# A change to a kernel

A Trainium2 kernel in raw Bass. Each change is traced through the code before it is run; then its result is given, and at the end why.

## The inputs

From the reference program:

~~~python
kernel_name = 'mk_cond_resid_d4_seqx_r8_13f0e5'
~~~

The reference program's inputs, by name, type and shape:

~~~text
x: float32 [64, 32, 512]
itok_B_2_6: int32 [64]
itok_B_0_15: int32 [64]
itok_B_0_7: int32 [64]
L0_cond_W_gate: float32 [1376, 512]
L0_cond_W_up: float32 [1376, 512]
L0_cond_W_down: float32 [512, 1376]
L0_cond_A_gate: float32 [1, 16, 16, 512]
L0_cond_B_gate: float32 [1, 16, 1376, 16]
L0_cond_A_up: float32 [1, 16, 16, 512]
L0_cond_B_up: float32 [1, 16, 1376, 16]
L0_cond_A_down: float32 [1, 16, 16, 1376]
L0_cond_B_down: float32 [1, 16, 512, 16]
L1_cond_weights: float32 [16, 32, 32]
L2_cond_W: float32 [512, 512]
L2_cond_Wr: float32 [8, 512]
L2_cond_A: float32 [8, 16, 512]
L2_cond_B: float32 [8, 512, 16]
L3_cond_weights: float32 [16, 32, 32]
~~~

## The kernel

This version passes the check below. Parts that the changes do not touch are left out, as marked.

~~~python
from contextlib import ExitStack
import numpy as np
import concourse.bass as bass
from concourse import mybir
F32 = mybir.dt.float32
F32R = mybir.dt.float32r
I32 = mybir.dt.int32
U32 = mybir.dt.uint32
ALU = mybir.AluOpType
ACT = mybir.ActivationFunctionType
AX_X = mybir.AxisListType.X
P = 128
BATCHES, CH, H = 64, 32, 512
F = 1376
RANK = 16
ADAPTERS = 16
CONDS = 16
EXPERTS = 8
LORA_SCALE = 0.5
LANG_BIAS = 5.0
SCALING = 2.0
ROWS = BATCHES * CH
HC = H // P
NT = ROWS // P
TB = P // CH
TR = TB * RANK
FC = -(-F // P)
CHUNKS = [(1024, F), (0, 512), (512, 1024)]
NC = len(CHUNKS)
STEPS = NT * NC
AW = 2 * TR
GATE0 = CHUNKS[0][1] - CHUNKS[0][0]
GATE0_PITCH = AW + GATE0 + AW
HALF = H // 2
AD_HALF = TR // 2
D_COLS = HALF + AD_HALF
A_GU = HC * 2 * RANK
A_WORDS = A_GU + FC * RANK
W13_FIRST = 8
BD = 6
H_HALF = EXPERTS * RANK // 2
L2_WIDTH = (HALF + H_HALF, HALF + H_HALF + EXPERTS)
L2_COLS = sum(L2_WIDTH)
def cw(f):
    return min(P, F - f * P)
def width(n):
    return CHUNKS[n][1] - CHUNKS[n][0]
def pieces_of(n):
    return range(CHUNKS[n][0] // P, -(-CHUNKS[n][1] // P))
CONST_COLS = {}
def const_array():
    p = np.arange(P)
    blocks = {
        "ident": np.eye(P),
        "scale_ch": LORA_SCALE * (p[:, None] // CH == np.arange(TB)[None, :]),
        "is_rank": p[:, None] // RANK % TB == np.arange(TB)[None, :],
        "is_ch": p[:, None] // CH == np.arange(TB)[None, :],
        "row_rank": (p % RANK)[:, None],
        "row_ch": (p % CH)[:, None],
        "row": p[:, None],
        "iota": np.broadcast_to(np.arange(EXPERTS), (P, EXPERTS)),
# ... lines 62 to 67 left out
CONSTS = const_array()
ORDER = [(0, 0), (0, 1), (1, 0), (0, 2), (1, 1), (1, 2)] + [(i, n) for i in range(2, NT) for n in range(NC)]
FREE = 6
def step_of(i, n):
    return ORDER.index((i, n))
def slot(s):
    return (0, 1, 2, 0, 1, 0)[s] if s < FREE else (s + 1) % 2
def slot_before(s):
    return max((k for k in range(s) if slot(k) == slot(s)), default=None)
def down_no(s):
    i, n = ORDER[s]
    return i * NC + n
def gu_done(i):
    return step_of(i, NC - 1) + 1
def x_pieces(i):
    return [(0, HC // 2), (HC // 2, HC)] if i == 0 else [(0, HC)]
def wgu_items(n, m):
    return [("wgu", n, m, c) for c in range(HC)]
def wd_items(n):
    return [("wd", f) for f in pieces_of(n)]
def first_items():
    w = wgu_items(0, 0)
    return [("x", 0, 0), w[0], w[1], ("x", 0, 1), w[2], w[3]] + wgu_items(0, 1) + [("x", 1, 0)]
def plain_loads(s):
    if s < 0:
        return (first_items() + wgu_items(1, 0) + wgu_items(1, 1) + wgu_items(2, 0) + wd_items(0) + wgu_items(2, 1)
                + wd_items(1) + wd_items(2))
    if s == 4:
        return [("x", 2, 0)]
    i, n = ORDER[s]
    return [("x", i + 1, 0)] if n == 0 and 2 <= i < NT - 1 else []
def a_items(i):
    return [("a", i, b) for b in range(TB)]
def gathers(s):
    if s < FREE:
        return {-1: a_items(0) + [("b", 0), ("b", 1)] + a_items(1),
                0: [("b", 2)],
                1: [("b", 3)],
                2: [("bd", 0), ("b", 4)],
                3: [("b", 5)] + a_items(2),
                4: [("b", 6)],
                5: [("bd", 1)]}[s]
    i, n = ORDER[s]
    out = []
    if s + 1 < STEPS:
        out.append(("b", s + 1))
    if n < 2 and i + 1 < NT:
        out += [("a", i + 1, b) for b in range(n * TB // 2, (n + 1) * TB // 2)]
    if n == 2:
        out.append(("bd", i))
    if 0 <= s - W13_FIRST < NT:
        out.append(("w13", s - W13_FIRST))
    return out
def lane_jobs(s):
    if s <= FREE:
        w2u = wgu_items(2, 1)
        return {-1: first_items() + [("at", 0)],
                0: wgu_items(1, 0) + [("tm", 0), ("b", 0), ("t", 0)] + wgu_items(1, 1) + [("b", 1), ("gate", 0)],
                1: [("at", 1)] + wgu_items(2, 0) + [("gate", 1), ("tm", 1), ("adt", 0), w2u[0], ("t", 1)] + w2u[1:],
                2: [("b", 2), ("adt", 1)] + wd_items(0) + [("act", 0), ("b", 3), ("gate", 2)],
                3: [("gate", 3)] + wd_items(1) + [("act", 1), ("b", 4)],
                4: [("gate", 4), ("bd", 0)] + wd_items(2) + [("act", 2), ("b", 5), ("x", 2, 0)],
                5: [("tdm", 0), ("td", 0), ("act", 3), ("x1", 0), ("at", 2), ("gate", 5), ("b", 6)],
                6: [("act", 4), ("tm", 2), ("act", 5), ("t", 2), ("adt", 2), ("bd", 1), ("tdm", 1), ("gate", 6),
                    ("b", 7)]}[s]
    i, n = divmod(s, NC)
    jobs = []
    if n == 0:
        if i < NT:
            jobs.append(("tm", i))
        jobs.append(("act", s - 1))
        if i < NT:
            jobs += [("t", i), ("bd", i - 1), ("tdm", i - 1), ("gate", s), ("b", s + 1)]
        else:
            jobs += [("bd", i - 1), ("tdm", i - 1), ("td", i - 1), ("x1", i - 1)]
    elif n == 1:
        jobs += [("td", i - 1), ("act", s - 1), ("x1", i - 1)]
        if i + 1 < NT:
            jobs.append(("x", i + 1, 0))
        jobs += [("gate", s), ("b", s + 1)]
    else:
        jobs.append(("act", s - 1))
        if i + 1 < NT:
            jobs.append(("at", i + 1))
        jobs.append(("gate", s))
        if i + 1 < NT:
            jobs += [("b", s + 1), ("adt", i + 1)]
    return jobs
NO_SPLIT = ("gate", "tm", "tdm", "x1")
def bass_conditioned_residual_chain(nc, x_t, x_rows, it_lora, it_cond, it_lang, wgu, wd, a_all, b_d,
                                    w13, w2ra_t, b2, consts, *rest):
    b_gu, (out,) = rest[:NC], rest[NC:]
    splits = [j for s in range(-1, STEPS + 1) for j in lane_jobs(s) if j[0] not in NO_SPLIT]
    split_no = {j: n + 1 for n, j in enumerate(splits)}
    with ExitStack() as ctx:
        def sb(name, shape, dt=F32, stack=ctx):
            return stack.enter_context(nc.sbuf_tensor(name, [P, *shape], dt))
        def ps(name, shape, stack=ctx):
            return stack.enter_context(nc.psum_tensor(name, [P, *shape], F32))
        def sb_raw(name, shape, stack=ctx):
            with nc.sbuf_tensor(name + "_raw", [P, *shape], F32) as raw:
                pass
            return sb(name, shape, F32R, stack), raw
        def sem(name):
            return ctx.enter_context(nc.semaphore(name))
        const_sb = sb("const_sb", [CONSTS.shape[1]])
        itok = sb("itok", [3, BATCHES], I32)
        sel = sb("sel", [3, NT])
        warm = sb("warm", [1])
        idx_batch = sb("idx_batch", [BATCHES], U32)
        idx_rank = sb("idx_rank", [NT], U32)
        idx_ch = sb("idx_ch", [NT], U32)
        w13_raw = sb("w13_raw", [NT, 2 * CH])
        x_scratch = nc.dram_tensor("x_after_l0", [ROWS, H], F32, kind="Internal").ap()
        def const(name):
            a, b = CONST_COLS[name]
            return const_sb[:, a:b]
        ident = const("ident")
        mem_a = ExitStack()
        a_raw = sb("a_raw", [TB, A_WORDS], F32, mem_a)
        xt0, xt0_raw = sb_raw("xt0", [2, HC, P], mem_a)
        wg0_sb, wg0_raw = sb_raw("wg0_sb", [2, HC, GATE0_PITCH], mem_a)
        wu0_sb, wu0_raw = sb_raw("wu0_sb", [2, HC, GATE0], mem_a)
        w1_sb, w1_raw = sb_raw("w1_sb", [2, 2, HC, width(1)], mem_a)
        w2_sb, w2_raw = sb_raw("w2_sb", [2, 2, HC, width(2)], mem_a)
        xt1, xt1_raw = sb_raw("xt1", [2, HC, P], mem_a)
        xt, xt_raw = (xt0, xt1), (xt0_raw, xt1_raw)
        wd_sb, wd_raw = sb_raw("wd_sb", [FC, 2, 2, AD_HALF + HALF + AD_HALF], mem_a)
        act = sb("act", [2, H], F32, mem_a)
        with nc.sbuf_tensor("a_raw1", [P, TB, A_WORDS], F32) as a_raw1:
            pass
        act_hl = sb("act_hl", [2, 2, HC, P], F32R, mem_a)
        b_sel, b_raw = sb_raw("b_sel", [2, 2, 2 * H], mem_a)
        t_m = sb("t_m", [2, 2, TR], F32, mem_a)
        t_hl = sb("t_hl", [2, 2, P], F32R, mem_a)
        picked = t_m[:, 0, 0, :]
        td = sb("td", [2, TR], F32, mem_a)
        td_hl = sb("td_hl", [P], F32R, mem_a)
        bd_hl, bd_hl_raw = sb_raw("bd_hl", [2, H], mem_a)
        x_res = sb("x_res", [2, H], F32, mem_a)
        mem_a.close()
        banks_a = ExitStack()
        gu_ps = {i: [ps(f"gu_ps{i}_{m}", [H], banks_a) for m in range(2)] for i in (1, 0)}
        down_ps = ps("down_ps", [2, H], banks_a)
        act_t = ps("act_t", [HC, P], banks_a)
        t_ps = ps("t_ps", [HC, P], banks_a)
        banks_a.close()
        x1 = sb("x1", [2, H])
        route = sb("route", [2, 64])
        w2ra_hl, w2ra_raw = sb_raw("w2ra_hl", [2, HC, L2_COLS])
        x2 = sb("x2", [3, H])
        bd_raw = sb("bd_raw", [2, 2, P])
        lang5 = sb("lang5", [NT, EXPERTS])
        order = sb("order", [2, EXPERTS], U32)
        x1_hl = sb("x1_hl", [2, 2, H], F32R)
        bd13_hl = sb("bd13_hl", [BD, 2, 2, P], F32R)
        b2_hl, b2_raw = sb_raw("b2_hl", [2, H])
        hg = sb("hg", [2, P])
        hgt_hl = sb("hgt_hl", [2, 2, P], F32R)
        x2t_hl = sb("x2t_hl", [2, 2, HC, P], F32R)
        x3 = sb("x3", [3, H])
        x3_hl = sb("x3_hl", [2, 2, H], F32R)
        y = sb("y", [2, H])
        l1_ps = ps("l1_ps", [H])
        x2t_ps = ps("x2t_ps", [HC, P])
        l2_ps = [ps(f"l2_ps{i}", [2, H]) for i in range(2)]
        hgt_ps = ps("hgt_ps", [H])
        l3_ps = ps("l3_ps", [H])
        def pieces(t):
            return [(0, H)] if t < NT - 1 else [(0, HALF), (HALF, H)]
        def l3_of(t, n):
            a, b = pieces(t)[n]
            return (l3_ps if t < NT - 1 else (l1_ps, hgt_ps)[n])[:, a:b]
        def halves(v, a, b):
            return v[:, a:b].rearrange("p (j n) -> p j n", n=HALF)
        def base_of(t, a, b):
            return l2_ps[t % 2][:, a // HALF:b // HALF, 0:HALF]
        def logits_of(t):
            at = L2_WIDTH[0]
            return l2_ps[t % 2][:, 1, at:at + EXPERTS]
        def h_of(t):
            return l2_ps[t % 2][:, :, HALF:HALF + H_HALF].rearrange("p j (e r) -> p j e r", r=RANK)
# ... lines 250 to 264 left out
        s_tm = sem("s_tm")
        s_tt = sem("s_tt")
        s_gu = sem("s_gu")
        s_silu = sem("s_silu")
        s_mul = sem("s_mul")
        s_actt = sem("s_actt")
        s_hi = sem("s_hi")
        s_lo = sem("s_lo")
        s_d = sem("s_d")
        s_tdm = sem("s_tdm")
        s_tdt = sem("s_tdt")
        s_dl = sem("s_dl")
        s_x1 = sem("s_x1")
        s_w = [sem(f"s_w{c}") for c in range(HC + 1)]
        s_w13 = sem("s_w13")
        s_x1in = [sem(f"s_x1in{i}") for i in range(2)]
        s_whi = sem("s_whi")
        s_wlo = sem("s_wlo")
        s_lang = sem("s_lang")
        s_bd = sem("s_bd")
        s_bdhi = sem("s_bdhi")
        s_bdlo = sem("s_bdlo")
        s_x1hi = sem("s_x1hi")
        s_x1lo = sem("s_x1lo")
        s_l1 = sem("s_l1")
        s_x2 = sem("s_x2")
        s_x2t = sem("s_x2t")
        s_x2thi = sem("s_x2thi")
        s_x2tlo = sem("s_x2tlo")
# ... lines 294 to 305 left out
        s_x3lo = sem("s_x3lo")
        s_l3 = sem("s_l3")
        s_y = sem("s_y")
        s_out = [sem(f"s_out{i}") for i in range(2)]
# ... lines 310 to 317 left out
        def gate_moving(i, n, c):
            if n or i < 2:
                return wgu_parts(n, 0, c)[1:]
            at = i % 2 * AW
            return [wg0_sb[:, part, c, at:at + AW + GATE0] for part in range(2)]
        def a_slot(i):
            return slice(0, AW) if i % 2 == 0 else slice(AW + GATE0, GATE0_PITCH)
        def bank(s, m):
            return gu_ps[slot(s)][m][:] if slot(s) < 2 else down_ps[:, m, :]
        def gate_of(s):
            i, n = ORDER[s]
            at = AW if n == 0 and i % 2 == 0 else 0
            return bank(s, 0)[:, at:at + width(n)]
        def up_of(s):
            return bank(s, 1)[:, 0:width(ORDER[s][1])]
        def t_of(i):
            at = 0 if i % 2 == 0 else GATE0
            return bank(step_of(i, 0), 0)[:, at:at + AW]
        def act_of(s):
            w = width(ORDER[s][1])
            return act[:, slot(s), 0:w] if slot(s) < 2 else x_res[:, 1, 0:w]
        def base_cols(i):
            at = (1 - i % 2) * AD_HALF
            return down_ps[:, :, at:at + HALF]
        def td_of(i):
            at = i % 2 * HALF
            return down_ps[:, :, at:at + AD_HALF]
# ... lines 345 to 375 left out
        def a_of(job):
            kind, i = job
            raw = a_raw1 if i == 1 else a_raw
            if kind == "at":
                return [(raw[:, :, 0:A_GU].rearrange("p b (c w) -> p c b w", c=HC),
                         *[wg0_sb[:, part, :, a_slot(i)].rearrange("p c (b w) -> p c b w", b=TB)
                           for part in range(2)])]
            out = []
            for half in range(2):
                first = half * TB // 2
                cols = slice(0, AD_HALF) if i % 2 == 0 else slice(AD_HALF + HALF, 2 * AD_HALF + HALF)
                out.append((raw[:, first:first + TB // 2, A_GU:].rearrange("p b (c r) -> p c b r", r=RANK),
                            *[wd_sb[:, :, part, half, cols].rearrange("p c (b r) -> p c b r", r=RANK)
                              for part in range(2)]))
            return out
        def w2_parts(n):
            if n < HC:
                return w2ra_raw[:, 1, n, :], w2ra_hl[:, 0, n, :], w2ra_hl[:, 1, n, :]
            return b2_raw[:, 1, :], b2_hl[:, 0, :], b2_hl[:, 1, :]
        def s_lo_of(job):
            return split_no[job]
        def chunk_done(n):
            return STEPS - NC + n + 1
        block = ctx.enter_context(nc.Block())
        @block.sync
        def _(sp):
            def store_tile(i):
                sp.wait_ge(s_x1, i + 1)
                sp.dma_start(x_scratch[i * P:(i + 1) * P, :], x_res[:, i % 2, :]).then_inc(s_xout[i % 2], 16)
            def load(it):
                kind = it[0]
# ... lines 407 to 411 left out
                elif kind == "wd":
                    src = wd[it[1] * P:it[1] * P + cw(it[1]), :].rearrange("p (j n) -> p j n", n=HALF)
                else:
                    _, i, h = it
                    if i >= 2:
                        sp.wait_ge(s_gu, gu_done(i - 2))
                    a, b = x_pieces(i)[h]
                    src = x_t[:, i, a * P:b * P].rearrange("p (c n) -> p c n", n=P)
                sp.dma_start(dst, src).then_inc(landing(it)[0], 16)
            def load_tile(t):
                sp.wait_ge(s_xout[t % 2], 16 * (t // 2 + 1))
                if t >= 2:
                    sp.wait_ge(s_x2, t - 1)
                sp.dma_start(x1[:, t % 2, :], x_scratch[t * P:(t + 1) * P, :]).then_inc(s_x1in[t % 2], 16)
            sp.dma_start(const_sb[:], consts).then_inc(s_const, 16)
            for s in range(-1, STEPS):
                for it in plain_loads(s):
                    load(it)
                if s == 0:
                    sp.dma_start(itok[:, 1, :], it_cond.partition_broadcast(P)).then_inc(s_const2, 16)
                    sp.dma_start(itok[:, 2, :], it_lang.partition_broadcast(P)).then_inc(s_const2, 16)
                if s == STEPS - 3:
                    sp.wait_ge(s_lo, s_lo_of(("adt", NT - 1)))
                    load_tile(0)
                    load_tile(1)
                if s == STEPS - 2:
                    sp.wait_ge(s_gu, chunk_done(0))
                    for c in range(HC):
                        sp.dma_start(w2_parts(c)[0], w2ra_t[c * P:(c + 1) * P, :]).then_inc(s_w[c], 16)
                if s == STEPS - 1:
                    sp.wait_ge(s_gu, chunk_done(1))
                    sp.dma_start(w2_parts(HC)[0], b2).then_inc(s_w[HC], 16)
                if s == 4:
                    sp.dma_start(x_res[:, 0, :], x_rows[0:P, :]).then_inc(s_xin[0], 16)
                if s == 5:
                    store_tile(0)
                    sp.wait_ge(s_actt, down_no(2) + 1)
                    sp.dma_start(x_res[:, 1, :], x_rows[P:2 * P, :]).then_inc(s_xin[1], 16)
                if s >= FREE:
                    i, n = ORDER[s]
                    if n == 1:
                        store_tile(i - 1)
                    if n == 2:
                        sp.wait_ge(s_xout[i % 2], 16 * (i // 2))
                        sp.dma_start(x_res[:, i % 2, :], x_rows[i * P:(i + 1) * P, :]).then_inc(s_xin[i % 2], 16)
            load_tile(2)
            load_tile(3)
            store_tile(NT - 1)
            for t in range(4, NT + 5):
                if t < NT:
                    load_tile(t)
                if t >= 5:
                    u = t - 5
                    for n, (a, b) in enumerate(pieces(u)):
                        sp.wait_ge(s_y, u + n + 1)
                        sp.dma_start(out[u * P:(u + 1) * P, a:b], y[:, u % 2, a:b]).then_inc(s_out[u % 2], 16)
            for i in range(2):
                sp.wait_ge(s_out[i], 16 * sum(len(pieces(t)) for t in range(i, NT, 2)))
        @block.gpsimd
        def _(pool):
            def gather(dst, table, idx, s):
                nc.gpsimd.indirect_dma_start(
                    out=dst, out_offset=None, in_=table,
                    in_offset=bass.IndirectOffsetOnAxis(ap=idx, axis=0)).then_inc(s, 16)
            def gather_item(it):
                kind = it[0]
                if kind == "a":
                    _, i, b = it
                    if b == 0 and i == 0:
                        pool.wait_ge(s_idx, IDX_BATCH)
                    elif b == 0 and i >= 2:
                        pool.wait_ge(s_lo, s_lo_of(("adt", 0 if i == 2 else i - 1)))
                    at = i * TB + b
                    dst, landed = (a_raw1, s_a1_in) if i == 1 else (a_raw, s_a_in)
                    gather(dst[:, b, :], a_all, idx_batch[:, at:at + 1], landed)
                elif kind == "b":
                    s = it[1]
                    if s == 0:
                        pool.wait_ge(s_idx, IDX_RANK)
                    if s >= 2:
                        pool.wait_ge(s_gu, s - 1)
                    i, n = ORDER[s]
                    gather(parts(it)[0], b_gu[n], idx_rank[:, i:i + 1], landing(it)[0])
                elif kind == "bd":
                    i = it[1]
                    if i >= 1:
                        pool.wait_ge(s_dl, i)
                    gather(parts(it)[0], b_d, idx_rank[:, i:i + 1], landing(it)[0])
                else:
                    t = it[1]
                    if t == 0:
                        pool.wait_ge(s_idx, N_IDX)
                    gather(w13_raw[:, t, :], w13, idx_ch[:, t:t + 1], s_w13)
            def block_diagonals(t):
                if t >= 2:
                    pool.wait_ge(s_bdlo, t - 1)
                if t == 0:
                    pool.wait_ge(s_gu, chunk_done(0))
                    pool.wait_ge(s_w13, 16 * NT)
                for m in range(2):
                    ins = pool.tensor_tensor(
                        bd_raw[:, t % 2, m, :].rearrange("p (b d) -> p b d", b=TB),
                        w13_raw[:, t, m * CH:(m + 1) * CH].unsqueeze(1).to_broadcast([P, TB, CH]),
                        const("is_ch").unsqueeze(2).to_broadcast([P, TB, CH]), ALU.mult)
                ins.then_inc(s_bd, 1)
            def lows(t):
                pool.wait_ge(s_bdhi, t + 1)
                pool.tensor_tensor(bd13_hl[:, t % BD, 1, :, :], bd_raw[:, t % 2, :, :],
                                   bd13_hl[:, t % BD, 0, :, :].bitcast(F32), ALU.subtract).then_inc(s_bdlo, 1)
                pool.wait_ge(s_x1hi, t + 1)
                pool.tensor_tensor(x1_hl[:, t % 2, 1, :], x1[:, t % 2, :],
                                   x1_hl[:, t % 2, 0, :].bitcast(F32), ALU.subtract).then_inc(s_x1lo, 1)
            def low_x3(t):
                pool.wait_ge(s_x3hi, t + 1)
                pool.tensor_tensor(x3_hl[:, t % 2, 1, :], x3[:, t % 3, :],
                                   x3_hl[:, t % 2, 0, :].bitcast(F32), ALU.subtract).then_inc(s_x3lo, 1)
            for s in range(-1, STEPS):
                for job in gathers(s):
                    gather_item(job)
                if s == STEPS - 2:
                    block_diagonals(0)
                    block_diagonals(1)
                if s == STEPS - 1:
                    lows(0)
                    lows(1)
            block_diagonals(2)
            lows(2)
            for t in range(3, NT + 4):
                if t < NT:
                    block_diagonals(t)
                if 4 <= t < NT + 3:
                    low_x3(t - 4)
                if t < NT:
                    lows(t)
        @block.scalar
        def _(sc):
            sc.dma_start(itok[:, 0, :], it_lora.partition_broadcast(P)).then_inc(s_const, 16)
            sc.wait_ge(s_warm, 1)
            sc.activation(warm[:], warm[:], ACT.Silu)
            def hi(out_, in_):
                sc.copy(out_, in_).then_inc(s_hi, 1)
            def hi_all(operands):
                for raw, h, _ in operands:
                    ins = sc.copy(h, raw)
                ins.then_inc(s_hi, 1)
            def job_hi(job):
                kind = job[0]
                if kind in ("x1", "tm", "tdm"):
                    return
                if kind == "gate":
                    s = job[1]
                    sc.wait_ge(s_gu, s + 1)
                    if slot_before(s) is not None:
                        sc.wait_ge(s_actt, down_no(slot_before(s)) + 1)
                    sc.activation(act_of(s), gate_of(s), ACT.Silu).then_inc(s_silu, 1)
                elif kind == "act":
                    d = job[1]
                    sc.wait_ge(s_actt, d + 1)
                    if d == 0:
                        sc.wait_ge(s_lo, s_lo_of(("adt", 1)))
                    if d >= 2:
                        sc.wait_ge(s_d, d - 1)
                    for k, j0, j1 in act_blocks(d):
                        ins = sc.copy(act_hl[0:k, d % 2, 0, j0:j1, :], act_t[0:k, j0:j1, :])
                    ins.then_inc(s_hi, 1)
                elif kind == "at":
                    if job[1] == 1:
                        sc.wait_ge(s_a1_in, 16 * TB)
                    else:
                        sc.wait_ge(s_a_in, 16 * TB * max(job[1], 1))
                    hi_all(a_of(job))
                elif kind == "adt":
                    i = job[1]
                    if i >= 2:
                        sc.wait_ge(s_d, (i - 1) * NC)
                    hi_all(a_of(job))
                elif kind == "t":
                    i = job[1]
                    sc.wait_ge(s_tt, i + 1)
                    if i >= 2:
                        sc.wait_ge(s_gu, gu_done(i - 2))
                    hi(t_hl[:, i % 2, :, :], t_ps[:, 0:2, :])
                elif kind == "td":
                    i = job[1]
                    sc.wait_ge(s_tdt, i + 1)
                    if i >= 1:
                        sc.wait_ge(s_dl, i)
                    hi(td_hl[:], t_ps[:, 2, :])
                else:
                    landed, value = landing(job)
                    sc.wait_ge(landed, value)
                    raw, h, _ = parts(job)
                    hi(h, raw)
            def high_x2t(t):
                sc.wait_ge(s_x2t, t + 1)
                if t >= 2:
                    sc.wait_ge(s_base, t - 1)
                sc.copy(x2t_hl[:, t % 2, 0, :, :], x2t_ps[:]).then_inc(s_x2thi, 1)
            def high_hgt(t):
                sc.wait_ge(s_hgt, t + 1)
                if t >= 2:
                    sc.wait_ge(s_l2, t - 1)
                sc.copy(hgt_hl[:, t % 2, 0, :], hgt_ps[:, 0:P]).then_inc(s_hgthi, 1)
            def high_x3(t):
                if t >= 2:
                    sc.wait_ge(s_l3, t - 1)
                for n, (a, b) in enumerate(pieces(t)):
                    sc.wait_ge(s_x3, t + n + 1)
                    sc.copy(x3_hl[:, t % 2, 0, a:b], x3[:, t % 3, a:b]).then_inc(s_x3hi, 1)
            def exponential(t):
                sc.wait_ge(s_gap, t + 1)
                sc.activation(route[:, t % 2, 17:18], route[:, t % 2, 16:17], ACT.Exp, scale=-1.0).then_inc(s_exp, 1)
            def highs(t):
                if t == 0:
                    sc.wait_ge(s_gu, chunk_done(1))
                sc.wait_ge(s_bd, t + 1)
                if t >= BD:
                    sc.wait_ge(s_l3, t - BD + 1)
                sc.copy(bd13_hl[:, t % BD, 0, :, :], bd_raw[:, t % 2, :, :]).then_inc(s_bdhi, 1)
                sc.wait_ge(s_x1in[t % 2], 16 * (t // 2 + 1))
                if t >= 2:
                    sc.wait_ge(s_l1, t - 1)
                sc.copy(x1_hl[:, t % 2, 0, :], x1[:, t % 2, :]).then_inc(s_x1hi, 1)
            def high_w2(n):
                sc.wait_ge(s_w[n], 16)
                raw, h, _ = w2_parts(n)
                sc.copy(h, raw).then_inc(s_whi, 1)
            for s in range(-1, STEPS + 1):
                for job in lane_jobs(s):
                    if job == ("gate", STEPS - 1):
                        highs(1)
                    if job == ("td", NT - 1):
                        highs(2)
                        high_w2(HC)
                        high_x2t(1)
                    job_hi(job)
                if s == STEPS - 2:
                    for n in range(HC):
                        high_w2(n)
                    highs(0)
                if s == STEPS - 1:
                    high_x2t(0)
            for i in range(NT + 1):
                if i >= 1:
                    high_hgt(i - 1)
                    if i + 1 < NT:
                        high_x2t(i + 1)
                if i < NT:
                    exponential(i)
                if 1 <= i < NT - 1:
                    high_x3(i - 1)
                if i + 3 < NT:
                    highs(i + 3)
            high_x3(NT - 2)
            high_x3(NT - 1)
        @block.vector
        def _(ve):
            sub = [0]
            def step(ins):
                sub[0] += 1
                ins.then_inc(s_idx, 1)
                ve.wait_ge(s_idx, sub[0])
            def pick(n, mask, k):
                t = BATCHES // k
                step(ve.tensor_tensor(picked.rearrange("p (t k) -> p t k", k=k),
                                      itok[:, n, :].rearrange("p (t k) -> p t k", k=k),
                                      const(mask).unsqueeze(1).to_broadcast([P, t, k]), ALU.mult))
                step(ve.tensor_reduce(sel[:, n, 0:t], picked.rearrange("p (t k) -> p t k", k=k), AX_X, ALU.add))
            def batch_indices():
                ve.wait_ge(s_const, 32)
                step(ve.tensor_scalar(idx_batch[:], itok[:, 0, :], float(P), const("row"), ALU.mult, ALU.add))
                assert sub[0] == IDX_BATCH
            def rank_indices():
                pick(0, "is_rank", TB)
                step(ve.tensor_scalar(idx_rank[:], sel[:, 0, :], float(RANK), const("row_rank"),
                                      ALU.mult, ALU.add))
                assert sub[0] == IDX_RANK
            def tile_indices():
                ve.wait_ge(s_const2, 32)
                pick(1, "is_ch", TB)
                step(ve.tensor_scalar(idx_ch[:], sel[:, 1, :], float(CH), const("row_ch"), ALU.mult, ALU.add))
                pick(2, "is_ch", TB)
                assert sub[0] == N_IDX
            def lo(out_, raw, high):
                return ve.tensor_tensor(out_, raw, high.bitcast(F32), ALU.subtract)
            def mask_t(i):
                ve.wait_ge(s_tx, i + 1)
# ... lines 699 to 701 left out
                for m in range(2):
                    ins = ve.tensor_tensor(
                        t_m[:, m, :, :].rearrange("p d (b r) -> p d b r", r=RANK),
                        t[:, m, :, :].unsqueeze(1).to_broadcast([P, 2, TB, RANK]),
                        const("scale_ch").unsqueeze(1).unsqueeze(3).to_broadcast([P, 2, TB, RANK]), ALU.mult)
                ins.then_inc(s_tm, 1)
            def mask_td(i):
# ... lines 709 to 711 left out
                for d in range(2):
                    ins = ve.tensor_tensor(
                        td[:, d, :].rearrange("p (j b r) -> p j b r", j=2, r=RANK),
                        td_of(i).rearrange("p j (b r) -> p j b r", r=RANK),
                        const("scale_ch").rearrange("p (j b) -> p j b", j=2).unsqueeze(3).to_broadcast(
                            [P, 2, TB // 2, RANK]), ALU.mult)
                ins.then_inc(s_tdm, 1)
            def job_lo(job):
# ... lines 720 to 756 left out
            def add_x2(t):
                ve.wait_ge(s_l1, t + 1)
                if t >= 3:
                    ve.wait_ge(s_x3, t - 2)
                ve.tensor_tensor(x2[:, t % 3, :], x1[:, t % 2, :], l1_ps[:], ALU.add).then_inc(s_x2, 1)
            def low_x2t(t):
                ve.wait_ge(s_x2thi, t + 1)
                ve.tensor_tensor(x2t_hl[:, t % 2, 1, :, :], x2t_ps[:], x2t_hl[:, t % 2, 0, :, :].bitcast(F32),
                                 ALU.subtract).then_inc(s_x2tlo, 1)
            chain = [0]
            def link(ins):
                chain[0] += 1
                ins.then_inc(s_dve, 1)
                ve.wait_ge(s_dve, chain[0])
            def routing_parts(t):
                r = route[:, t % 2, :]
                return (r[:, 0:8], r[:, 8:16], r[:, 16:17], r[:, 17:18], r[:, 18:19], r[:, 19:20], r[:, 20:21],
                        r[:, 24:32], r[:, 32:40], r[:, 40:48])
            def route_top(t):
                logits, top, gap, _, _, _, _, ids, _, _ = routing_parts(t)
                ve.wait_ge(s_logits, t + 1)
                if t == 0:
                    ve.wait_ge(s_lang, 2)
                link(ve.tensor_tensor(logits, logits_of(t), lang5[:, t, :], ALU.add))
                link(ve.max(top, logits))
                ve.tensor_tensor(gap, top[:, 0:1], top[:, 1:2], ALU.subtract).then_inc(s_gap, 1)
                link(ve.max_index(order[:, t % 2, :], top, logits))
                link(ve.tensor_copy(ids, order[:, t % 2, :]))
            def route_gates(t):
                _, _, _, e, e1, w0, w1, ids, g0, g1 = routing_parts(t)
                ve.wait_ge(s_exp, t + 1)
                link(ve.tensor_scalar(e1, e, 1.0, 1.0 / SCALING, ALU.add, ALU.mult))
                link(ve.reciprocal(w0, e1))
                link(ve.tensor_tensor(w1, w0, e, ALU.mult))
                ve.tensor_scalar(g0, const("iota"), ids[:, 0:1], w0, ALU.is_equal, ALU.mult)
                link(ve.tensor_scalar(g1, const("iota"), ids[:, 1:2], w1, ALU.is_equal, ALU.mult))
                link(ve.tensor_tensor(g0, g0, g1, ALU.add))
                if t >= 2:
                    ve.wait_ge(s_hgt, t - 1)
                ve.wait_ge(s_base, t + 1)
                ve.tensor_tensor(hg[:, t % 2, :].rearrange("p (j e r) -> p j e r", j=2, r=RANK), h_of(t),
                                 g0.rearrange("p (j e) -> p j e", j=2).unsqueeze(3).to_broadcast(
                                     [P, 2, EXPERTS // 2, RANK]), ALU.mult).then_inc(s_hg, 1)
            def low_hgt(t):
                ve.wait_ge(s_hgthi, t + 1)
                ve.tensor_tensor(hgt_hl[:, t % 2, 1, :], hgt_ps[:, 0:P], hgt_hl[:, t % 2, 0, :].bitcast(F32),
                                 ALU.subtract).then_inc(s_hgtlo, 1)
            def add_x3(t):
                if t >= 3:
                    ve.wait_ge(s_y, t - 2)
                for n, (a, b) in enumerate(pieces(t)):
                    ve.wait_ge(s_l2, t + n + 1)
                    ve.tensor_tensor(halves(x3[:, t % 3, :], a, b), halves(x2[:, t % 3, :], a, b), base_of(t, a, b),
                                     ALU.add).then_inc(s_x3, 1)
            def low_last_x3():
                t = NT - 1
                for n, (a, b) in enumerate(pieces(t)):
                    ve.wait_ge(s_x3hi, t + n + 1)
                    ve.wait_ge(s_x3lo, t + n)
                    ve.tensor_tensor(x3_hl[:, t % 2, 1, a:b], x3[:, t % 3, a:b],
                                     x3_hl[:, t % 2, 0, a:b].bitcast(F32), ALU.subtract).then_inc(s_x3lo, 1)
            def add_y(t):
                if t >= 2:
                    ve.wait_ge(s_out[t % 2], 16 * (t // 2))
                for n, (a, b) in enumerate(pieces(t)):
                    ve.wait_ge(s_l3, t + n + 1)
                    ve.tensor_tensor(y[:, t % 2, a:b], x3[:, t % 3, a:b], l3_of(t, n),
                                     ALU.add).then_inc(s_y, 1)
            ve.memset(warm[:], 0.0).then_inc(s_warm, 1)
            batch_indices()
            def low_w2(n):
                ve.wait_ge(s_whi, n + 1)
                raw, h, l = w2_parts(n)
                lo(l, raw, h).then_inc(s_wlo, 1)
            for s in range(-1, STEPS + 1):
                for job in lane_jobs(s):
                    if job == ("wgu", 0, 0, 2):
                        rank_indices()
                    if job == ("gate", STEPS - 1):
                        ve.tensor_tensor(lang5[:], const("iota").unsqueeze(1).to_broadcast([P, NT, EXPERTS]),
                                         sel[:, 2, :].unsqueeze(2).to_broadcast([P, NT, EXPERTS]),
                                         ALU.is_equal).then_inc(s_lang, 1)
                        ve.wait_ge(s_lang, 1)
# ... lines 840 to 843 left out
                        add_x2(1)
                        low_w2(HC)
                    if job == ("td", NT - 1):
                        low_x2t(1)
                    if job == ("x1", NT - 1):
                        add_x2(2)
                    job_lo(job)
                if s == 4:
                    tile_indices()
                if s == STEPS - 2:
                    for n in range(HC):
                        low_w2(n)
                if s == STEPS - 1:
                    low_x2t(0)
            route_gates(0)
            for i in range(NT + 2):
                if 1 <= i <= NT:
                    low_hgt(i - 1)
                if i == NT:
                    add_y(NT - 3)
                if 1 <= i < NT:
                    route_top(i)
                if i == NT - 1:
                    route_gates(i)
                if 1 <= i and i + 1 < NT:
                    low_x2t(i + 1)
                if 1 <= i <= NT:
                    add_x3(i - 1)
                if i == NT:
                    low_last_x3()
                if 1 <= i < NT - 1:
                    route_gates(i)
                if 1 <= i and i + 2 < NT:
                    add_x2(i + 2)
                if i >= 2 and i != NT - 1:
                    add_y(i - 2)
        @block.tensor
        def _(pe):
            def product(out_, stationary, moving, start, stop):
                pe.matmul(out_, stationary[0], moving[0], start=start, stop=False, skip_group_check=True)
                pe.matmul(out_, stationary[0], moving[1], start=False, stop=False, skip_group_check=True)
                return pe.matmul(out_, stationary[1], moving[0], start=False, stop=stop, skip_group_check=True)
            def stacked(out_, stationary, moving):
                pe.matmul(out_, stationary, moving[0], start=False, stop=False, skip_group_check=True)
                return pe.matmul(out_, stationary, moving[1], start=False, stop=True, skip_group_check=True)
            def x_of(i, c):
                return xt[i % 2][:, 0, c, :], xt[i % 2][:, 1, c, :]
            def x_a(i):
                pe.wait_ge(s_lo, s_lo_of(("at", i)))
                for c in range(HC):
                    mm = product(t_of(i), x_of(i, c), [wg0_sb[:, part, c, a_slot(i)] for part in range(2)], False, False)
                mm.then_inc(s_tx, 1)
# ... lines 896 to 923 left out
            def adapters(s):
# ... lines 925 to 929 left out
                for m in range(2):
                    mm = stacked((gate_of, up_of)[m](s), t_hl[:, i % 2, m, :],
                                 [b_sel[:, s % 2, part, m * w:(m + 1) * w] for part in range(2)])
                mm.then_inc(s_gu, 1)
            def transpose_act(d):
                i, n = divmod(d, NC)
# ... lines 936 to 963 left out
            def transpose_td(i):
                pe.wait_ge(s_tdm, i + 1)
                pe.transpose(t_ps[:, 2, :], td[:].rearrange("p d n -> p (d n)"), ident).then_inc(s_tdt, 1)
            def down_adapters(i):
                pe.wait_ge(s_lo, max(s_lo_of(("td", i)), s_lo_of(("bd", i))))
                for half in range(2):
                    cols = slice(half * HALF, (half + 1) * HALF)
                    mm = stacked(base_cols(i)[:, half, :], td_hl[:], [bd_hl[:, part, cols] for part in range(2)])
                mm.then_inc(s_dl, 1)
            def mix(bank, t, m, x_hl):
                return product(bank, (bd13_hl[:, t % BD, 0, m, :], bd13_hl[:, t % BD, 1, m, :]),
                               (x_hl[:, t % 2, 0, :], x_hl[:, t % 2, 1, :]), True, True)
            def l1(t):
                pe.wait_ge(s_x1lo, t + 1)
                if t == 0:
                    pe.wait_ge(s_mul, STEPS - 1)
                else:
                    pe.wait_ge(s_x2, t)
                mix(l1_ps[:], t, 0, x1_hl).then_inc(s_l1, 1)
            def transpose_x2(t):
                pe.wait_ge(s_x2, t + 1)
                if t >= 1:
                    pe.wait_ge(s_x2tlo, t)
                for c in range(HC):
                    mm = pe.transpose(x2t_ps[:, c, :], x2[:, t % 3, c * P:(c + 1) * P], ident)
                mm.then_inc(s_x2t, 1)
            def l2_base(t, half, c0=0, c1=HC):
                if half == 1:
                    pe.wait_ge(s_x2tlo, t + 1)
                    if t == 0:
                        pe.wait_ge(s_mul, STEPS)
                    if t == 1:
                        pe.wait_ge(s_x1, NT)
# ... lines 997 to 1023 left out
            def l3(t):
# ... lines 1025 to 1029 left out
                for n, (a, b) in enumerate(pieces(t)):
                    pe.wait_ge(s_x3lo, t + n + 1)
                    mix(l3_of(t, n), t, 1, x3_hl[:, :, :, a:b]).then_inc(s_l3, 1)
            def whole(part, s):
                part(s, 0, HC)
# ... lines 1035 to 1077 left out
            adapters(6)
            for s in range(FREE + 1, STEPS):
                i, n = ORDER[s]
                gate(s, 0, HC // 2)
# ... lines 1082 to 1086 left out
                if n == 1:
                    down_adapters(i - 1)
                if s == STEPS - 1:
                    l1(0)
                up(s, HC // 2, HC)
                if n == 0:
                    transpose_t(i)
                else:
                    adapters(s)
                if s == STEPS - 1:
                    transpose_x2(0)
                down(s - 1)
                if n == 0:
                    adapters(s)
            transpose_act(STEPS - 1)
            l2_base(0, 1)
            l1(1)
            down(STEPS - 1)
            transpose_x2(1)
            l2_base(0, 0, 0, HC // 2)
# ... lines 1107 to 1127 left out
IDX_BATCH = 1
IDX_RANK = IDX_BATCH + 3
N_IDX = IDX_RANK + 3 + 2
CHUNKS_AT = [sum(width(k) for k in range(n)) for n in range(NC)]
def act_blocks(s):
    ks = [cw(f) for f in pieces_of(s % NC)]
    full = sum(k == P for k in ks)
    return [(P, 0, full)] + [(k, full, full + 1) for k in ks[full:]]
def kernel(**inputs):
# ... lines 1137 to 1139 left out
    def chunk_t(w, n):
        return w.T[:, CHUNKS[n][0]:CHUNKS[n][1]].reshape(HC, P, -1).transpose(1, 0, 2).reshape(P, -1)
# ... lines 1142 to 1151 left out
    arrays = {
# ... lines 1153 to 1158 left out
        "b_d": a["L0_cond_B_down"][0].transpose(0, 2, 1).reshape(ab, H),
        "w13": np.concatenate([a["L1_cond_weights"], a["L3_cond_weights"]], axis=2).reshape(CONDS * CH, 2 * CH),
        "w2ra_t": np.concatenate([a["L2_cond_W"][:HALF], a_l2[:H_HALF], a["L2_cond_W"][HALF:], a_l2[H_HALF:],
                                  a["L2_cond_Wr"]]).T,
# ... lines 1163 to 1169 left out
    args = [nc.dram_tensor(k, v.shape, mybir.dt.from_np(v.dtype), kind="ExternalInput").ap()
            for k, v in arrays.items()]
    args.append(nc.dram_tensor("out", (ROWS, H), F32, kind="ExternalOutput").ap())
    bass_conditioned_residual_chain(nc, *args)
    r = run_bass_kernel_spmd(nc, [arrays], core_ids=[0])
    return r.results[0]["out"].reshape(BATCHES, CH, H)
~~~

## The check

Each version is built for the chip and then run in the instruction-level simulator with its race detector on. The run must end, and the outputs must be finite and agree with the reference within bounds. A version can fail by a data race, a semaphore race, a deadlock, NaN or inf, wrong values, a read of memory that it has not written, or a refusal by the build. The simulator fills memory that was never written with NaN and refuses most reads of bytes that still belong to an earlier tile.

## Change 1, to the kernel above

~~~diff
--- before.py
+++ after.py
@@ -37,7 +37,7 @@
 A_GU = HC * 2 * RANK
 A_WORDS = A_GU + FC * RANK
 W13_FIRST = 8
-BD = 6
+BD = 8
 H_HALF = EXPERTS * RANK // 2
 L2_WIDTH = (HALF + H_HALF, HALF + H_HALF + EXPERTS)
 L2_COLS = sum(L2_WIDTH)
@@ -177,8 +177,8 @@
         idx_batch = sb("idx_batch", [BATCHES], U32)
         idx_rank = sb("idx_rank", [NT], U32)
         idx_ch = sb("idx_ch", [NT], U32)
-        w13_raw = sb("w13_raw", [NT, 2 * CH])
         x_scratch = nc.dram_tensor("x_after_l0", [ROWS, H], F32, kind="Internal").ap()
+        bd_scratch = nc.dram_tensor("bd13", [NT, P, 4 * P], F32, kind="Internal").ap()
         def const(name):
             a, b = CONST_COLS[name]
             return const_sb[:, a:b]
@@ -205,6 +205,9 @@
         td_hl = sb("td_hl", [P], F32R, mem_a)
         bd_hl, bd_hl_raw = sb_raw("bd_hl", [2, H], mem_a)
         x_res = sb("x_res", [2, H], F32, mem_a)
+        w13_raw = sb("w13_raw", [2, 2 * CH], F32, mem_a)
+        bd_raw = sb("bd_raw", [2, P], F32, mem_a)
+        bd_hl13, bd_hl13_raw = sb_raw("bd_hl13", [2, 2, P], mem_a)
         mem_a.close()
         banks_a = ExitStack()
         gu_ps = {i: [ps(f"gu_ps{i}_{m}", [H], banks_a) for m in range(2)] for i in (1, 0)}
@@ -216,11 +219,10 @@
         route = sb("route", [2, 64])
         w2ra_hl, w2ra_raw = sb_raw("w2ra_hl", [2, HC, L2_COLS])
         x2 = sb("x2", [3, H])
-        bd_raw = sb("bd_raw", [2, 2, P])
         lang5 = sb("lang5", [NT, EXPERTS])
         order = sb("order", [2, EXPERTS], U32)
+        bd13_hl, bd13_raw = sb_raw("bd13_hl", [BD, 2, 2, P])
         x1_hl = sb("x1_hl", [2, 2, H], F32R)
-        bd13_hl = sb("bd13_hl", [BD, 2, 2, P], F32R)
         b2_hl, b2_raw = sb_raw("b2_hl", [2, H])
         hg = sb("hg", [2, P])
         hgt_hl = sb("hgt_hl", [2, 2, P], F32R)
@@ -276,7 +278,9 @@
         s_dl = sem("s_dl")
         s_x1 = sem("s_x1")
         s_w = [sem(f"s_w{c}") for c in range(HC + 1)]
-        s_w13 = sem("s_w13")
+        s_w13 = [sem(f"s_w13_{i}") for i in range(2)]
+        s_bdout = sem("s_bdout")
+        s_bdin = [sem(f"s_bdin{i}") for i in range(BD)]
         s_x1in = [sem(f"s_x1in{i}") for i in range(2)]
         s_whi = sem("s_whi")
         s_wlo = sem("s_wlo")
@@ -423,6 +427,15 @@
                 if t >= 2:
                     sp.wait_ge(s_x2, t - 1)
                 sp.dma_start(x1[:, t % 2, :], x_scratch[t * P:(t + 1) * P, :]).then_inc(s_x1in[t % 2], 16)
+            def store_bd(t):
+                sp.wait_ge(s_bdlo, t + 1)
+                sp.dma_start(bd_scratch[t, :, :], bd_hl13_raw[:].rearrange("p a m n -> p (a m n)")).then_inc(s_bdout, 16)
+            def load_bd(t):
+                sp.wait_ge(s_bdout, 16 * (t + 1))
+                if t >= BD:
+                    sp.wait_ge(s_l3, t - BD + 1)
+                sp.dma_start(bd13_raw[:, t % BD, :, :, :].rearrange("p a m n -> p (a m n)"),
+                             bd_scratch[t, :, :]).then_inc(s_bdin[t % BD], 16)
             sp.dma_start(const_sb[:], consts).then_inc(s_const, 16)
             for s in range(-1, STEPS):
                 for it in plain_loads(s):
@@ -430,6 +443,8 @@
                 if s == 0:
                     sp.dma_start(itok[:, 1, :], it_cond.partition_broadcast(P)).then_inc(s_const2, 16)
                     sp.dma_start(itok[:, 2, :], it_lang.partition_broadcast(P)).then_inc(s_const2, 16)
+                if 0 <= s - W13_FIRST - 2 < NT:
+                    store_bd(s - W13_FIRST - 2)
                 if s == STEPS - 3:
                     sp.wait_ge(s_lo, s_lo_of(("adt", NT - 1)))
                     load_tile(0)
@@ -438,9 +453,13 @@
                     sp.wait_ge(s_gu, chunk_done(0))
                     for c in range(HC):
                         sp.dma_start(w2_parts(c)[0], w2ra_t[c * P:(c + 1) * P, :]).then_inc(s_w[c], 16)
+                    for t in range(3):
+                        load_bd(t)
                 if s == STEPS - 1:
                     sp.wait_ge(s_gu, chunk_done(1))
                     sp.dma_start(w2_parts(HC)[0], b2).then_inc(s_w[HC], 16)
+                    for t in range(3, BD):
+                        load_bd(t)
                 if s == 4:
                     sp.dma_start(x_res[:, 0, :], x_rows[0:P, :]).then_inc(s_xin[0], 16)
                 if s == 5:
@@ -460,6 +479,8 @@
             for t in range(4, NT + 5):
                 if t < NT:
                     load_tile(t)
+                if BD <= t < NT:
+                    load_bd(t)
                 if t >= 5:
                     u = t - 5
                     for n, (a, b) in enumerate(pieces(u)):
@@ -501,23 +522,24 @@
                     t = it[1]
                     if t == 0:
                         pool.wait_ge(s_idx, N_IDX)
-                    gather(w13_raw[:, t, :], w13, idx_ch[:, t:t + 1], s_w13)
+                    if t >= 2:
+                        pool.wait_ge(s_bd, t - 1)
+                    gather(w13_raw[:, t % 2, :], w13, idx_ch[:, t:t + 1], s_w13[t % 2])
             def block_diagonals(t):
-                if t >= 2:
-                    pool.wait_ge(s_bdlo, t - 1)
-                if t == 0:
-                    pool.wait_ge(s_gu, chunk_done(0))
-                    pool.wait_ge(s_w13, 16 * NT)
+                pool.wait_ge(s_w13[t % 2], 16 * (t // 2 + 1))
+                if t >= 1:
+                    pool.wait_ge(s_bdlo, t)
                 for m in range(2):
                     ins = pool.tensor_tensor(
-                        bd_raw[:, t % 2, m, :].rearrange("p (b d) -> p b d", b=TB),
-                        w13_raw[:, t, m * CH:(m + 1) * CH].unsqueeze(1).to_broadcast([P, TB, CH]),
+                        bd_raw[:, m, :].rearrange("p (b d) -> p b d", b=TB),
+                        w13_raw[:, t % 2, m * CH:(m + 1) * CH].unsqueeze(1).to_broadcast([P, TB, CH]),
                         const("is_ch").unsqueeze(2).to_broadcast([P, TB, CH]), ALU.mult)
                 ins.then_inc(s_bd, 1)
-            def lows(t):
+            def low_bd(t):
                 pool.wait_ge(s_bdhi, t + 1)
-                pool.tensor_tensor(bd13_hl[:, t % BD, 1, :, :], bd_raw[:, t % 2, :, :],
-                                   bd13_hl[:, t % BD, 0, :, :].bitcast(F32), ALU.subtract).then_inc(s_bdlo, 1)
+                pool.tensor_tensor(bd_hl13[:, 1, :, :], bd_raw[:], bd_hl13[:, 0, :, :].bitcast(F32),
+                                   ALU.subtract).then_inc(s_bdlo, 1)
+            def low_x1(t):
                 pool.wait_ge(s_x1hi, t + 1)
                 pool.tensor_tensor(x1_hl[:, t % 2, 1, :], x1[:, t % 2, :],
                                    x1_hl[:, t % 2, 0, :].bitcast(F32), ALU.subtract).then_inc(s_x1lo, 1)
@@ -528,21 +550,20 @@
             for s in range(-1, STEPS):
                 for job in gathers(s):
                     gather_item(job)
-                if s == STEPS - 2:
-                    block_diagonals(0)
-                    block_diagonals(1)
+                t = s - W13_FIRST - 2
+                if 0 <= t < NT:
+                    low_bd(t)
+                if 0 <= t + 1 < NT:
+                    block_diagonals(t + 1)
                 if s == STEPS - 1:
-                    lows(0)
-                    lows(1)
-            block_diagonals(2)
-            lows(2)
+                    low_x1(0)
+                    low_x1(1)
+            low_x1(2)
             for t in range(3, NT + 4):
-                if t < NT:
-                    block_diagonals(t)
                 if 4 <= t < NT + 3:
                     low_x3(t - 4)
                 if t < NT:
-                    lows(t)
+                    low_x1(t)
         @block.scalar
         def _(sc):
             sc.dma_start(itok[:, 0, :], it_lora.partition_broadcast(P)).then_inc(s_const, 16)
@@ -621,13 +642,14 @@
             def exponential(t):
                 sc.wait_ge(s_gap, t + 1)
                 sc.activation(route[:, t % 2, 17:18], route[:, t % 2, 16:17], ACT.Exp, scale=-1.0).then_inc(s_exp, 1)
-            def highs(t):
+            def high_bd(t):
+                sc.wait_ge(s_bd, t + 1)
+                if t >= 1:
+                    sc.wait_ge(s_bdout, 16 * t)
+                sc.copy(bd_hl13[:, 0, :, :], bd_raw[:]).then_inc(s_bdhi, 1)
+            def high_x1(t):
                 if t == 0:
                     sc.wait_ge(s_gu, chunk_done(1))
-                sc.wait_ge(s_bd, t + 1)
-                if t >= BD:
-                    sc.wait_ge(s_l3, t - BD + 1)
-                sc.copy(bd13_hl[:, t % BD, 0, :, :], bd_raw[:, t % 2, :, :]).then_inc(s_bdhi, 1)
                 sc.wait_ge(s_x1in[t % 2], 16 * (t // 2 + 1))
                 if t >= 2:
                     sc.wait_ge(s_l1, t - 1)
@@ -639,16 +661,18 @@
             for s in range(-1, STEPS + 1):
                 for job in lane_jobs(s):
                     if job == ("gate", STEPS - 1):
-                        highs(1)
+                        high_x1(1)
                     if job == ("td", NT - 1):
-                        highs(2)
+                        high_x1(2)
                         high_w2(HC)
                         high_x2t(1)
                     job_hi(job)
+                if 0 <= s - W13_FIRST - 1 < NT:
+                    high_bd(s - W13_FIRST - 1)
                 if s == STEPS - 2:
+                    high_x1(0)
                     for n in range(HC):
                         high_w2(n)
-                    highs(0)
                 if s == STEPS - 1:
                     high_x2t(0)
             for i in range(NT + 1):
@@ -661,7 +685,7 @@
                 if 1 <= i < NT - 1:
                     high_x3(i - 1)
                 if i + 3 < NT:
-                    highs(i + 3)
+                    high_x1(i + 3)
             high_x3(NT - 2)
             high_x3(NT - 1)
         @block.vector
@@ -782,12 +806,14 @@
                 ve.tensor_tensor(gap, top[:, 0:1], top[:, 1:2], ALU.subtract).then_inc(s_gap, 1)
                 link(ve.max_index(order[:, t % 2, :], top, logits))
                 link(ve.tensor_copy(ids, order[:, t % 2, :]))
-            def route_gates(t):
-                _, _, _, e, e1, w0, w1, ids, g0, g1 = routing_parts(t)
+            def route_weights(t):
+                _, _, _, e, e1, w0, w1, _, _, _ = routing_parts(t)
                 ve.wait_ge(s_exp, t + 1)
                 link(ve.tensor_scalar(e1, e, 1.0, 1.0 / SCALING, ALU.add, ALU.mult))
                 link(ve.reciprocal(w0, e1))
                 link(ve.tensor_tensor(w1, w0, e, ALU.mult))
+            def route_gates(t):
+                _, _, _, _, _, w0, w1, ids, g0, g1 = routing_parts(t)
                 ve.tensor_scalar(g0, const("iota"), ids[:, 0:1], w0, ALU.is_equal, ALU.mult)
                 link(ve.tensor_scalar(g1, const("iota"), ids[:, 1:2], w1, ALU.is_equal, ALU.mult))
                 link(ve.tensor_tensor(g0, g0, g1, ALU.add))
@@ -855,6 +881,7 @@
                         low_w2(n)
                 if s == STEPS - 1:
                     low_x2t(0)
+            route_weights(0)
             route_gates(0)
             for i in range(NT + 2):
                 if 1 <= i <= NT:
@@ -864,9 +891,12 @@
                 if 1 <= i < NT:
                     route_top(i)
                 if i == NT - 1:
+                    route_weights(i)
                     route_gates(i)
                 if 1 <= i and i + 1 < NT:
                     low_x2t(i + 1)
+                if 1 <= i < NT - 1:
+                    route_weights(i)
                 if 1 <= i <= NT:
                     add_x3(i - 1)
                 if i == NT:
@@ -975,6 +1005,7 @@
                                (x_hl[:, t % 2, 0, :], x_hl[:, t % 2, 1, :]), True, True)
             def l1(t):
                 pe.wait_ge(s_x1lo, t + 1)
+                pe.wait_ge(s_bdin[t % BD], 16 * (t // BD + 1))
                 if t == 0:
                     pe.wait_ge(s_mul, STEPS - 1)
                 else:
~~~

### Trace

1. The hunks in order.
- `BD` goes from 6 to 8.
- `w13_raw` shrinks from 16 tiles to 2 slots and moves into `mem_a`. DRAM `bd_scratch` [16,128,512] is new.
- `bd_raw` [2,P] and `bd_hl13` with its raw alias join the end of `mem_a`.
- The late `bd_raw` goes. `bd13_hl` gets a raw alias and sits before `x1_hl`.
- `s_w13` becomes two semaphores; `s_bdout` and eight `s_bdin` are new.
- sync: `store_bd` at s=10..25, `load_bd` 0..2 at s=46, 3..7 at s=47, 8..15 in the tail.
- gpsimd: the gather is slotted, and `lows` splits into `low_bd` and `low_x1`.
- scalar: `highs` splits; `high_x1(0)` now precedes `high_w2`.
- vector: `route_weights` is split out and runs before `add_x3`.
- tensor: `l1` waits on `s_bdin`.

2. Space, in bytes per partition. NT=16, STEPS=48. The `mem_a` tensors up to `x_res` sum to 4864+4096+19456+11264+32768+32768+4096+56320+4096+8192+16384+1024+2048+512+512+4096+4096 = 206592. The new ones add 512+1024+2048 = 3584, while 4096 leaves the permanent area. The peak falls by 512, so there is room if the passing kernel has room. Lines of `const_array` are left out, but they count equally in both.

3. Late layout, offsets from the start of `mem_a`. `x1` 0..4096, `route` to 4608, `w2ra_hl` to 25344, `x2` to 31488, `lang5` to 32000, `order` to 32064, `bd13_hl` to 48448, `x1_hl` to 56640, `b2_hl` to 60736, `hg` to 61760, `hgt_hl` to 63808, `x2t_hl` to 72000, `x3` to 78144, `x3_hl` to 86336, `y` to 90432. Early: `wg0_sb` 8960..28416, `wu0_sb` to 39680, `w1_sb` to 72448, `w2_sb` to 105216. The new staging buffers begin at 206592, clear of every late tensor.

4. Does `load_bd(0..2)` hit live weights? They write 32064..38208, inside `wu0_sb`. Sync has passed `sp.wait_ge(s_gu, chunk_done(0))`, value 46. The increment is on the last matmul of `adapters(45)`, after `up` of that step, and matmuls complete in order, as the Trainium skill's TensorE page states. Slot 3 is 38208..40256 and crosses into `w1_sb`; slots 3..7 follow `chunk_done(1)`, value 47. Both boundaries fit.

5. The other shifted tensors. `x1_hl` and `b2_hl` lie in `w1_sb` and are written behind `chunk_done(1)`. `x2t_hl` ends at 72000, below 72448; scalar reaches `high_x2t(0)` only after the wait in `high_x1(0)`, and vector follows `s_x2thi`. `lang5` and `order` stay in `wu0_sb`; vector has gone through `low_w2`, whose data landed after value 46. `x3` and later tensors cross into `w2_sb`, but are written only after l2 results, which PE issues beyond step 47's matmuls.

6. Removed waits: `block_diagonals(0)` waited on `chunk_done(0)` and 16*NT. The first protected the overlaid `bd_raw`, which is no longer overlaid. Gpsimd's late write to `x1_hl` is behind `s_x1hi`, which is behind scalar's wait for 47. That one closes transitively.

7. Gather slots. Gather t runs at s=8+t, `block_diagonals(t)` at s=9+t. t=0: waits `N_IDX`; vector makes indices after s=4. t=2 at s=10 waits `s_bd` >= 1, given by the block of t=0 issued at s=9. t=15 at s=23 waits 14, issued through s=22. Arrival values `16 * (t // 2 + 1)`: t=0 16, t=2 32, t=14 128. Gather t+2 cannot start before block t, which has waited for gather t, so two transfers never share a semaphore in flight.

8. One-slot pipeline: can `bd_raw` or `bd_hl13` be overwritten early? `high_bd(t)` waits `s_bd` t+1 and `s_bdout` 16*t. `low_bd(t)` waits `s_bdhi` t+1. `block_diagonals(t+1)` waits `s_bdlo` t+1, so both readers of `bd_raw` are finished. The store waits `s_bdlo` t+1, which implies the high part. `high_bd(1)` needs 16, meaning store 0 has landed; `low_bd(1)` inherits that. At t=15 the value needed is 240. Stores are also serial, so `s_bdout` is unambiguous.

9. Is there a cycle? At s=t+9, scalar ends by waiting for block t (pool at s) and store t-1 (sync at s). Pool at s first gathers `b` s+1, needing `s_gu` >= s; scalar's own lane s already needed that gather. Pool's `low_bd(t-1)` needs `high_bd(t-1)`, from scalar at s-1. Sync at s has an x load needing `s_gu` no higher than s, and earlier iterations wait on `s_x1` from lanes up to s-1. All those precede scalar's end of s, and none needs scalar at s+1. For `n == 2`, ("bd", i) needs `s_dl` i, issued by PE at the preceding n=1 step. No cycle appears in printed lines; interiors of `gate` and `down` are left out.

10. Loads back. `load_bd(t)` waits `s_bdout` 16*(t+1), so the DRAM row has landed. Both sides have 512 words per partition, F32 to F32, plain HWDGE. `l1(t)` waits `s_bdin[t % BD]`: t=0 16, t=7 16, t=8 32, t=15 32. Load 8 waits `s_l3` >= 1, so `l3(0)`, last reader of slot 0, is done. Load 15 waits 8. `l3(t)` needs no separate wait, since PE has already waited in `l1(t)`.

11. Can the sync tail stall? At iteration t it has already waited for y(t-6), so `s_l3` is at least t-5, above the required t-7. `load_bd(t)` issues beside `load_tile(t)`, before waiting for y(t-5), so `l1(t)` is fed as before.

12. Scalar reorder. `high_x1(0)` waits `s_gu` >= 47 before `high_w2`. Does PE step 46 need `low_w2`? Its adapters need b(46), t of tile 15 and free banks, all from lanes through 46, already issued by scalar and vector. `load_tile(0)` was issued at sync s=45. No block.

13. Vector split. `route_weights(i)` waits `s_exp`; scalar does `high_hgt(i-1)`, `high_x2t(i+1)`, `exponential(i)` before `high_x3(i-1)`. The needed gap comes from `route_top(i)`, earlier on vector. So moving it before `add_x3` makes no cycle. `w0` and `w1` are linked; `route_gates` reads them after completion. For i=0 and i=15 both halves are called in order.

14. Values: ACT writes the high part as F32R and Pool the low part as F32R; DMA copies the bytes unchanged in order (a, m, n), the order `mix` indexes. The F32 alias is bytewise the same allocation. The Trainium skill does not say of any rule against a float32r matmul reading DMA-landed bytes. `bd13_hl` is fully written before `l1`, and GpSimd touches only SBUF. Ten more semaphores is a small addition.

15. Weighing: no fault was found. The riskiest access is `load_bd(3)` across the `wu0_sb`/`w1_sb` boundary, closed by `sp.wait_ge(s_gu, chunk_done(1))`. Slot reuse from t=8 is closed by `sp.wait_ge(s_l3, t - BD + 1)`. The expectation is a pass, with residual doubt over left-out lines and the new DMA-fed float32r operand.

Verdict before the run: it passes the check (chance of passing: 86 in 100).

### Result

The version read memory that it had not written, or went out of bounds.

~~~text
RuntimeError: Attempt to read data for sbuf tensor bd_hl13_raw (id: 42) accessed memory that's potentially conflicting with
  - bd_hl13 (line 164, 
~~~

## Trying a fix

The message, cut after `line 164,`, says that a read of `bd_hl13_raw` met bytes that belong to `bd_hl13`. `sb_raw` lays the two over the same bytes. `high_bd` and `low_bd` write through `bd_hl13`, then the added `store_bd` reads through the raw name. The kernel's other raw aliases are landed by DMA and read raw before the float32r name is written. The same slip waits in reverse: `load_bd` lands through `bd13_raw`, while `mix` reads `bd13_hl`. The store must read `bd_hl13`. The loaded slot needs an engine write under `bd13_hl`, with its own count for `l1`. Pool suits, since the change relieved its tail, and `lo` in `low_w2` already rewrites aliased bytes in place. Landing directly as float32r from sync would be a cast, which the Trainium skill's DMA page reserves for GpSimd.

~~~diff
--- before.py
+++ after.py
@@ -281,4 +281,5 @@
         s_w13 = [sem(f"s_w13_{i}") for i in range(2)]
         s_bdout = sem("s_bdout")
+        s_bdready = sem("s_bdready")
         s_bdin = [sem(f"s_bdin{i}") for i in range(BD)]
         s_x1in = [sem(f"s_x1in{i}") for i in range(2)]
@@ -430,5 +431,6 @@
             def store_bd(t):
                 sp.wait_ge(s_bdlo, t + 1)
-                sp.dma_start(bd_scratch[t, :, :], bd_hl13_raw[:].rearrange("p a m n -> p (a m n)")).then_inc(s_bdout, 16)
+                sp.dma_start(bd_scratch[t, :, :],
+                             bd_hl13[:].bitcast(F32).rearrange("p a m n -> p (a m n)")).then_inc(s_bdout, 16)
             def load_bd(t):
                 sp.wait_ge(s_bdout, 16 * (t + 1))
@@ -541,4 +543,6 @@
                                    ALU.subtract).then_inc(s_bdlo, 1)
             def low_x1(t):
+                pool.wait_ge(s_bdin[t % BD], 16 * (t // BD + 1))
+                pool.tensor_copy(bd13_hl[:, t % BD, :, :, :], bd13_raw[:, t % BD, :, :, :]).then_inc(s_bdready, 1)
                 pool.wait_ge(s_x1hi, t + 1)
                 pool.tensor_tensor(x1_hl[:, t % 2, 1, :], x1[:, t % 2, :],
@@ -1006,5 +1010,5 @@
             def l1(t):
                 pe.wait_ge(s_x1lo, t + 1)
-                pe.wait_ge(s_bdin[t % BD], 16 * (t // BD + 1))
+                pe.wait_ge(s_bdready, t + 1)
                 if t == 0:
                     pe.wait_ge(s_mul, STEPS - 1)
~~~

Each read now uses the name under which its bytes were last written, and `l1(t)` waits for Pool's copy of slot t. Reloading slot t % BD waits for `l3`, which follows that copy. The copy adds one semaphore and no SBUF, and its values are already rounded. Sync issues load t before it waits for y(t-5), so Pool should not close a cycle. Residual risks are the four-dimensional copy, the bitcast DMA source and a fault hidden behind the first. Chance of passing: 84 in 100.

The patched version passed the check.

The run confirms that the patched version passes, though not on a chip. The store hunk moves the same bytes under their owner's name. The load hunks, which no run tested alone, add a Pool copy of bytes that are already right, with a semaphore, and give up the direct feed from `load_bd` to `l1`. "The loaded slot needs an engine write" is stronger than the runs show. The claim about "other raw aliases" rests partly on left-out lines.

## Why change 1 failed

The deciding rule comes from the message and from the check's statement that the simulator refuses most reads of bytes that still belong to an earlier tile: an SBUF source of a `dma_start` must be read through the tensor under whose name the bytes were last written, and waits do not change that. Before the change, the printed low and high parts were read by `mix` straight from the tensor that Pool and scalar had written, with no DMA and no alias between them.

A chip would not be harmed by the store's fault: the address and bytes are the same, `s_bdlo` orders both writers before the store, and the bitcast moves the same bytes. Only the checker objects.

The trace in hindsight. Step 14 went wrong in what it drew from "The F32 alias is bytewise the same allocation." The addresses are equal, but it took that for permission to read and did not ask under which name the bytes were last written. Step 15 then named `load_bd(3)` as the riskiest access, and not the read in `store_bd`. `sb_raw` shows the raw tensor's `with` block closing before the F32R tensor is opened. Setting the writes of `high_bd` and `low_bd` beside the source of `store_bd` would have shown the mismatch before the run. Step 8 examined the same store for order only. Step 10 missed the mirror case in `load_bd`, which the patched version also avoids; no run reached it unmended, so that the check would refuse it is inferred.

Step 7's "so two transfers never share a semaphore in flight" holds for each `s_w13` slot.

To carry over. When a change adds a DMA through an `sb_raw` alias, list for each read the tensor name under which the bytes were last written; a DMA's read through the closed raw name of bytes written through the live tensor is refused even when the semaphores order it.
